# A change to a kernel

A Trainium2 kernel in raw Bass. Each change is traced through the code before it is run; then its result is given, and at the end why.

## The inputs

From the reference program:

~~~python
kernel_name = 'mk_seq_preln_d1_jaxref_r4_775e1c'
~~~

The reference program's inputs, by name, type and shape:

~~~text
L0_attn_x: float32 [16, 512, 256]
L0_attn_alpha: float32 []
L0_attn_Wq: float32 [256, 256]
L0_attn_bq: float32 [256]
L0_attn_Wk: float32 [256, 256]
L0_attn_bk: float32 [256]
L0_attn_Wv: float32 [256, 256]
L0_attn_bv: float32 [256]
L0_attn_W_o: float32 [16, 16, 16]
L0_attn_Wfc: float32 [256, 256]
L0_attn_bfc: float32 [256]
L0_ffn_W1: float32 [8, 256, 512]
L0_ffn_b1: float32 [8, 512]
L0_ffn_W3: float32 [8, 256, 512]
L0_ffn_b3: float32 [8, 512]
L0_ffn_W2: float32 [8, 512, 256]
L0_ffn_b2: float32 [8, 256]
L0_ffn_Wg: float32 [256, 8]
L0_ffn_bg: float32 [8]
L0_ffn_Wf: float32 [256, 256]
L0_ffn_bf: float32 [256]
~~~

## The kernel

This version passes the check below. Parts that the changes do not touch are left out, as marked.

~~~python
import numpy as np
import concourse.bass as bass
from concourse import mybir
from contextlib import ExitStack
F32 = mybir.dt.float32
F16 = mybir.dt.float16
BF16 = mybir.dt.bfloat16
I32 = mybir.dt.int32
U32 = mybir.dt.uint32
U16 = mybir.dt.uint16
ALU = mybir.AluOpType
ACT = mybir.ActivationFunctionType
AX = mybir.AxisListType
P = 128
B, S, D, H, HD = 16, 512, 256, 16, 16
MAX_W, MIN_W = 120, 24
HALF_MAX = MAX_W // 2
NT = S // P
NC = D // P
# ... lines 20 to 26 left out
HELD = 6
EPS = 1e-5
NE, HID, TOPK = 8, 512, 2
FT = 256
NB = FT // P
# ... lines 32 to 39 left out
M_TOKEN, M_GATES = 0, 2
USED = META
ROW = 2 * D + META
# ... lines 43 to 61 left out
def exists(b):
    return 0 <= b < B
def wait(eng, sem, value):
    if value <= 0:
        return
    eng.wait_ge(sem, value)
def after(eng, sem, value):
    if isinstance(value, int) and value <= 0:
        return
    eng.wait_ge(sem, value)
# ... lines 72 to 98 left out
        bank, _, value = job(stage, b, k)
        eng.wait_ge(s_full[bank], value)
def taken(eng, s_free, stage, b, k):
    if exists(b):
        bank, _, value = job(stage, b, k)
        eng.wait_ge(s_free[bank], value)
# ... lines 105 to 119 left out
def fill(nc, sp, io, kept, e, s_fill):
    at = sp.value_load(kept["table"][0:1, T_FILL, e:e + 1], min_val=e * REGION, max_val=e * REGION + TOKENS)
    for part in range(FILLS):
        sp.dma_start(io["routed"][bass.ds(at + part * FILL_ROWS, FILL_ROWS), :].rearrange("(p b) r -> p b r", p=P), kept["fill_rows"][:]).then_inc(s_fill, 16)
def build_setup(nc, io, keep):
    with ExitStack() as ctx:
        def sb(name, shape, dt=F32):
            return ctx.enter_context(nc.sbuf_tensor(name, shape, dt))
        def sem(name):
            return ctx.enter_context(nc.semaphore(name))
# ... lines 130 to 143 left out
        sg = sb("sg", [P, 8])
        dist_i = sb("dist_i", [P, WIN], I32)
        dist = sb("dist", [P, WIN])
        dneg = sb("dneg", [P, WIN])
# ... lines 148 to 153 stand in the diff
        token_i = sb("token_i", [P, NT], I32)
        p_w2f = ctx.enter_context(nc.psum_tensor("p_w2f", [P, 2, KC, D], F32))
        p_set = ctx.enter_context(nc.psum_tensor("p_set", [P, 4, 512], F32))
        T_BANK, ALL_BANK, WC_BANK, BIAS_BANK = range(4)
# ... lines 158 to 160 left out
        s_w2, s_w2f = [sem(f"s_w2in{e}") for e in range(EARLY)], [sem(f"s_w2fst{p}") for p in range(2)]
        s_ld, s_al, s_b2, s_rest = (sem(n) for n in ("s_ld", "s_al", "s_b2", "s_rest"))
        s_id, s_iota, s_mag, s_magt, s_diag, s_all, s_flu = (sem(n) for n in ("s_id", "s_iota", "s_mag", "s_magt", "s_diag", "s_all", "s_flu"))
        s_exp, s_exped, s_wf, s_wfc, s_b2a, s_b2p, s_b2c = (sem(n) for n in ("s_exp", "s_exped", "s_wfp", "s_wfc", "s_b2a", "s_b2p", "s_b2c"))
        s_wc, s_wcc, s_bias = sem("s_wc"), sem("s_wcc"), sem("s_bias")
        xt, xn, s_x, s_mv1, s_rs1, s_xn = (keep[n] for n in ("x_in", "xn", "s_x", "s_mv1", "s_rs1", "s_xn"))
# ... lines 167 to 169 left out
        def _(sp):
            def load_x(b):
                for t in range(NT):
                    sp.dma_start(xt[b][:, t, :], io["x"][b, P * t:P * t + P, :]).then_inc(s_x[b], 16)
# ... lines 174 to 181 left out
            sp.dma_start(alpha[:], io["alpha"].to_broadcast([P, 1])).then_inc(s_al, 16)
            for k in range(2):
                sp.dma_start(first2[:, k:k + 1], io["x"][0:1, S - 2 + k, 0:1].to_broadcast([P, 1])).then_inc(s_al, 16)
            sp.dma_start(wf[:], io["Wf"].rearrange("(c p) n -> p c n", p=P)).then_inc(s_b2, 16)
            sp.dma_start(b2_t[:], io["b2"]).then_inc(s_b2, 16)
# ... lines 187 to 193 stand in the diff
            load_x(1)
            sp.wait_ge(s_rest, 16 * REST)
        @block.gpsimd
        def _(pool):
            for name in ("ident", "ident_bf", "ident_h"):
# ... lines 199 to 201 left out
            nc.gpsimd.memset(keep["ones_bf"][:], 1.0)
# ... lines 203 to 207 left out
            for name in ("ident", "ident_bf", "ident_h"):
# ... lines 209 to 211 left out
            nc.gpsimd.affine_select(out=keep["before_bf"][:], in_=keep["ones_bf"][:], compare_op=ALU.is_gt, fill=0.0,
# ... lines 213 to 219 left out
            nc.gpsimd.tensor_scalar(keep["runs"][:], expert_i[:], float(REGION), -float(REGION), ALU.mult, ALU.add)
            nc.gpsimd.tensor_scalar(keep["region_row"][:], expert_i[:], float(REGION), -float(REGION), ALU.mult, ALU.add)
# ... lines 222 to 225 left out
        def _(act):
            def sigmoid_exp(k):
                act.wait_ge(s_exp, k + 1)
                nc.scalar.activation(sg[:, 4 * k + 1:4 * k + 2], sg[:, 4 * k:4 * k + 1], ACT.Exp, scale=-1.0).then_inc(s_exped, 1)
# ... lines 230 to 235 left out
            last.then_inc(s_xn, 1)
            sigmoid_exp(0)
            sigmoid_exp(1)
            for e in range(EARLY):
# ... lines 240 to 242 left out
                nc.scalar.activation(w2f[e % 2][:], p_w2f[:, e % 2], ACT.Copy).then_inc(s_wfc, 1)
# ... lines 244 to 248 left out
        def _(pe):
            pe.wait_ge(s_id, 1)
            pe.wait_ge(s_mag, 1)
            nc.tensor.transpose(p_set[0:MAG_COLS, T_BANK, 0:P], mag[:], keep["ident"][:]).then_inc(s_magt, 1)
# ... lines 253 to 255 left out
            nc.tensor.matmul(p_set[:, ALL_BANK, MAG_COLS:MAG_COLS + 2], ones[:], fluct[:], start=True, stop=True, skip_group_check=True).then_inc(s_all, 1)
# ... lines 257 to 267 left out
            for a in range(NC):
                last = nc.tensor.matmul(p_set[:, WC_BANK, D * a:D * a + D], wo_blocks[:, a, :], wfc[:, a, :], start=(a == 0), stop=True,
                                        skip_group_check=True)
# ... lines 271 to 280 left out
                last = nc.tensor.matmul(p_set[:, BIAS_BANK, 0:D], bv_wide[:, a, :], keep["wc"][:, a, :], start=(a == 0), stop=(a == NC - 1))
            last.then_inc(s_bias, 1)
        @block.vector
        def _(dve):
# ... lines 285 to 299 left out
            nc.vector.tensor_scalar(keep["var1"][:], keep["mv1"][:, :, 1], EPS, X_SCALE ** -2, ALU.add, ALU.mult).then_inc(s_mv1, 1)
# ... lines 301 to 322 left out
            nc.vector.tensor_scalar(mag_diag[:], keep["ident"][0:MAG_COLS, 0:MAG_COLS], mag_top[:], None, ALU.mult).then_inc(s_diag, 1)
# ... lines 324 to 361 left out
            for k, n in enumerate(("q", "k", "v")):
                nc.vector.scalar_tensor_tensor(keep[f"w{n}_lo"][:], w_in[n][:], mag_inv[:, k:k + 1], keep[f"w{n}_hi"][:],
                                               ALU.mult, ALU.subtract)
            dve.wait_ge(s_exped, 1)
            nc.vector.tensor_scalar(sg[:, 2:3], sg[:, 1:2], 1.0, None, ALU.add)
            nc.vector.tensor_scalar(sg[:, 3:4], p_set[:, ALL_BANK, MAG_COLS:MAG_COLS + 1], 1.0 / (B * D), None, ALU.mult)
            dve.drain()
            nc.vector.reciprocal(sg[:, 2:3], sg[:, 2:3])
            nc.vector.tensor_tensor(sg[:, 3:4], sg[:, 3:4], first2[:, 1:2], ALU.subtract)
            dve.drain()
            nc.vector.scalar_tensor_tensor(sg[:, 4:5], sg[:, 3:4], sg[:, 2:3], first2[:, 1:2], ALU.mult, ALU.add).then_inc(s_exp, 1)
            dve.wait_ge(s_b2, 32)
            nc.vector.tensor_copy(b2_all[:], b2_t[:, :, :, None].to_broadcast([P, NC, NE, P])).then_inc(s_b2a, 1)
            dve.wait_ge(s_rest, 16 * REST)
            nc.vector.tensor_copy(bv_wide[:], bv_cols[:, :, None].to_broadcast([P, NC, P]))
            dve.wait_ge(s_exped, 2)
            nc.vector.tensor_scalar(sg[:, 6:7], sg[:, 5:6], 1.0, None, ALU.add)
# ... lines 379 to 381 left out
            nc.vector.tensor_scalar(sg[:, 7:8], sg[:, 6:7], float(MAX_W - MIN_W), float(MIN_W), ALU.mult, ALU.add)
            dve.drain()
            nc.vector.tensor_scalar(keep["mask"][:], dist[:], sg[:, 7:8], NEG, ALU.is_gt, ALU.mult)
            dve.wait_ge(s_wc, 1)
            nc.vector.tensor_copy(keep["wc"][:].rearrange("p a d -> p (a d)"), p_set[:, WC_BANK, :]).then_inc(s_wcc, 1)
# ... lines 387 to 393 stand in the diff
        def sb(name, shape, dt=F32):
            return ctx.enter_context(nc.sbuf_tensor(name, shape, dt))
        def pb(name, shape, dt=F32):
            return ctx.enter_context(nc.psum_tensor(name, shape, dt))
        def sem(name):
            return ctx.enter_context(nc.semaphore(name))
        xt, xn, wf = keep["x_in"], keep["xn"], keep["wf"]
        x2 = sb("x2_sb", [P, NT, D])
        x2n = sb("x2n", [P, NT, D])
        rows = [sb(f"rows{p}", [P, NT, ROW], F16) for p in range(3)]
        xh = [sb(f"xh{p}", [P, NC, S], F16) for p in range(2)]
        xl = [sb(f"xl{p}", [P, NC, S], F16) for p in range(2)]
        qf = sb("qf", [P, 4, S])
        qk_hi = sb("qk_hi", [P, 4, S], F16)
        qk_lo = sb("qk_lo", [P, 4, S], F16)
# ... lines 409 to 414 left out
        m_rows = sb("m_rows", [Q, P], F16)
# ... lines 416 to 437 left out
        s_tab, s_mags, s_fill = sem("s_tab"), sem("s_mags"), sem("s_fill_first")
# ... lines 439 to 443 left out
        s_magw, s_magr, s_wsum = sem("s_magw"), sem("s_magr"), sem("s_wsum")
        s_wld, s_wmag, s_wall, s_winv, s_whi, s_wlo, s_wst = (
            sem(n) for n in ("s_wld", "s_wmag", "s_wall", "s_winv", "s_whi", "s_wlo", "s_wst"))
# ... lines 447 to 449 left out
        p_sh = pb("p_sh", [P, 2, 512])
        mag_dram = nc.dram_tensor("mag_dram", [NE, P, N_MATS], F32, kind="Internal").ap()
        qk_dram = nc.dram_tensor("qk_dram", [2, 2, NC, 2, 3, Q, S], F16, kind="Internal").ap()
        s_x, s_mv1, s_rs1, s_xn = (keep[n] for n in ("s_x", "s_mv1", "s_rs1", "s_xn"))
        s_w2, s_wfp, s_wfc, s_w2f = sem("s_w2_late"), sem("s_wfp_late"), sem("s_wfc_late"), [sem(f"s_w2f_late{p}") for p in range(2)]
        s_stage = [sem(f"s_stage{w}") for w in range(2)]
# ... lines 456 to 462 stand in the diff
        s_xh, s_qk = sem("s_xh"), sem("s_qk")
# ... lines 464 to 470 stand in the diff
        MROW_DMAS = 4
        HALF = PAIRS // 2
        STEPS = range(FIRST_STEP, LAST_STEP + 1)
        LATE = NE - EARLY
        w2_t = [t[:].rearrange("p a s -> p (a s)").rearrange("p (c h) -> p c h", c=NC) for t in (x2, x2n, xt2, att)]
        assert LATE == len(w2_t) and 2 * LATE == len(LATE_ROUNDS)
        @block.sync
        def _(sp):
# ... lines 479 to 481 left out
            def load_x(b):
                taken(sp, s_free, "D", b - HELD, 1)
                for t in range(NT):
                    sp.dma_start(xt[b % HELD][:, t, :], io["x"][b, P * t:P * t + P, :]).then_inc(s_x[b % HELD], 16)
# ... lines 486 to 491 left out
            def stack(b, gk, w):
                dst = (qs, ks)[w][b % 2]
                wait(sp, s_st, ROUNDS * (b - 2) + NK * gk + NK)
                sp.wait_ge(s_stage[w], 16 * STAGE_DMAS * (b + 1))
                for e in range(2):
                    src = qk_dram[b % 2, w, gk, e].rearrange("r (d h s) t -> (r d) h (s t)", d=HD, h=2)
                    sp.dma_start(dst[Q * e:Q * e + 3 * HD, :, :].rearrange("p (h g s) t -> p g h (s t)", h=2, g=2)[:, gk],
# ... lines 499 to 508 left out
            def store_max(b):
                taken(sp, s_free, "M", b, 0)
                for e in range(2):
                    p0 = Q * e + 3 * HD
                    for half in range(2):
# ... lines 514 to 520 stand in the diff
                stage(b, 0)
                load_x(b + 2)
                stage(b, 1)
                for gk in range(2):
                    for w in range(2):
                        stack(b, gk, w)
            for i in STEPS:
# ... lines 528 to 540 left out
                if stored_expert(i) is not None:
# ... lines 542 to 544 left out
                if stored_expert(i) is not None:
# ... lines 546 to 550 left out
                if i == B - 1:
                    sp.wait_ge(s_wst, 16 * (2 * N_MATS + 1) * NE)
                    for part in range(2):
                        sp.dma_start(keep["w_first"][part][:], io["w_split"][0, part].rearrange("p (k c) -> p k c", k=N_MATS)).then_inc(s_mags, 16)
# ... lines 555 to 560 left out
        def _(pool):
            def rstd(var, rs):
                return nc.gpsimd.tensor_tensor(rs[:], var[:], keep["neg_half"][:], ALU.pow)
            def norm(b):
                pool.wait_ge(s_mv1, b + 1)
                wait(pool, s_xn, b)
# ... lines 567 to 569 left out
            def split_qk(b, k):
                taken(pool, s_free, "QK", b, k)
                nc.gpsimd.tensor_tensor(qk_lo[:, k, :], qf[:, k, :], qk_hi[:, k, :], ALU.subtract).then_inc(s_qk, 1)
            def note(b):
                words = rows[b % 3][:, :, 2 * D:ROW]
                pool.wait_ge(s_ch, b + 1)
                nc.gpsimd.tensor_copy(words[:, :, M_TOKEN:M_TOKEN + 2].bitcast(I32)[:, :, 0], keep["token"][:])
                nc.gpsimd.tensor_copy(words[:, :, M_GATES:META].bitcast(F32), gates[:]).then_inc(s_noted, 1)
                pool.drain()
                nc.gpsimd.tensor_scalar(keep["token"][:], keep["token"][:], float(S), 0.0, ALU.add, ALU.add)
# ... lines 580 to 584 left out
                    nc.gpsimd.indirect_dma_start(out=io["routed"], out_offset=bass.IndirectOffsetOnAxis(
                        ap=slots[b % 3][:, j, t:t + 1], axis=0), in_=rows[b % 3][:, t, :].bitcast(U16), in_offset=None).then_inc(s_scat[b % 3], 16)
            def all_magnitudes(e):
                pool.wait_ge(s_wsum, e + 1)
                nc.gpsimd.tensor_tensor(w_all[:], w_sum[:], keep["half"][:], ALU.pow).then_inc(s_wall, 1)
# ... lines 590 to 606 stand in the diff
            for b in range(LEAD_BATCHES):
                if b:
                    norm(b)
                for k in range(4):
# ... lines 611 to 618 stand in the diff
                    low_rows(i - 2)
                if exists(i - 3) and i - 3 < PROMPT:
                    scatter(i - 3, 0)
                if exists(i - 2):
                    note(i - 2)
# ... lines 624 to 627 left out
                if stored_expert(i) is not None:
# ... lines 629 to 632 left out
                if stored_expert(i) is not None:
                    low_weights(stored_expert(i), 1)
                if exists(i + 3):
                    split_qk(i + 3, 3)
                if stored_expert(i) is not None:
                    low_weights(stored_expert(i), 2)
                if exists(i - 3) and i - 3 < PROMPT:
# ... lines 640 to 647 stand in the diff
                    for j in range(TOPK):
                        scatter(i - 2, j)
                if split_expert(i) is not None:
                    all_magnitudes(split_expert(i))
# ... lines 652 to 654 left out
        def _(act):
            def norm(b):
                act.wait_ge(s_rs1, b + 1)
                filled(act, s_full, "T", b - 1, 1)
                for t in range(NT):
                    last = nc.scalar.activation(xn[:, t, :], xt[b % HELD][:, t, :], ACT.Identity, bias=shift1[:, t:t + 1], scale=rs1[:, t:t + 1])
                last.then_inc(s_xn, 1)
            def second_norm(b):
                act.wait_ge(s_rs2, b + 1)
                filled(act, s_full, "G", b - 1, 1)
                wait(act, s_lo2, b)
                for t in range(NT):
                    last = nc.scalar.activation(x2n[:, t, :], x2[:, t, :], ACT.Identity, bias=shift2[:, t:t + 1], scale=rs2[:, t:t + 1])
                last.then_inc(s_x2n, 1)
            def transposed_hi(b, c):
# ... lines 670 to 673 left out
                nc.scalar.activation(xh[b % 2][:, c, :], p_sh[:, bank, :], ACT.Copy).then_inc(s_xh, 1)
            def scaled_qk(b, k):
                bank, _, full = job("QK", b, k)
                wait(act, s_qk, 4 * b + k - 3)
                wait(act, s_stage[k // 2], 16 * STAGE_DMAS * b)
                act.wait_ge(s_full[bank], full)
                nc.scalar.activation(qf[:, k, :], p_sh[:, bank, :], ACT.Identity, bias=keep["qk_bias"][:, k:k + 1],
                                     scale=unscale[:, k // 2:k // 2 + 1])
                nc.scalar.activation(qk_hi[:, k, :], p_sh[:, bank, :], ACT.Identity, bias=keep["qk_bias"][:, k:k + 1],
                                     scale=unscale[:, k // 2:k // 2 + 1]).then_inc(s_free[bank], 1)
            def scaled_values(b, k):
                if k == 0:
                    wait(act, s_pv, ROUNDS * (b - 2))
                bank, _, full = job("V", b, k)
                act.wait_ge(s_full[bank], full)
                nc.scalar.activation(v[b % 3][:, 4 * k:4 * k + 4, :, 0:HD].rearrange("p j u d -> p (j u) d"),
                                     p_sh[:, bank, :].rearrange("p (n d) -> p n d", d=HD), ACT.Copy, scale=unscale[:, 2:3]).then_inc(s_free[bank], 1)
            def exps(b, n):
# ... lines 692 to 694 left out
                wait(act, s_pv, r - 2)
                nc.scalar.activation(probs[r % 3][:, :, 0:hi - lo].rearrange("p (e s) w -> p e s w", e=2),
                                     p_exp[:, :, 0:2 * WIN].rearrange("p e (s w) -> p e s w", s=2)[:, :, :, 0:hi - lo],
                                     ACT.Exp, scale=unscale[:, 3:4]).then_inc(s_pr, 1)
            def maxima(b):
                bank, _, full = job("M", b, 0)
                act.wait_ge(s_full[bank], full)
                wait(act, s_mrow, 16 * MROW_DMAS * b)
                nc.scalar.activation(m_rows[:], p_sh[0:Q, bank, 0:P], ACT.Copy, scale=-1.0 / M_SCALE).then_inc(s_free[bank], 1)
            def gate_operand(b, c):
                bank, _, full = job("G", b, c)
                act.wait_ge(s_full[bank], full)
                nc.scalar.activation(xt2[:, c, :], p_sh[:, bank, :], ACT.Copy).then_inc(s_free[bank], 1)
            def logit_rows(b):
                bank, _, full = job("G", b, 2)
                act.wait_ge(s_full[bank], full)
                nc.scalar.activation(lg_rows[:], p_sh[:, bank, 0:P], ACT.Copy).then_inc(s_free[bank], 1)
            def high_rows(b):
                act.wait_ge(s_x2n, b + 1)
                wait(act, s_scat[b % 3], 128 * (b // 3))
                nc.scalar.activation(rows[b % 3][:, :, 0:D], x2n[:], ACT.Copy).then_inc(s_hi2, 1)
# ... lines 716 to 718 left out
            def keep_late(h):
                act.wait_ge(s_wfp, h + 1)
                wait(act, s_w2f[h % 2], 16 * (h // 2))
                nc.scalar.activation(out_t[:, h % 2, :], p_out[:, h % 2, :], ACT.Copy).then_inc(s_wfc, 1)
                act.wait_ge(s_wfc, h + 1)
                act.dma_start(io["w2f"][EARLY + h // 2, :, S * (h % 2):S * (h % 2) + S], out_t[:, h % 2, :]).then_inc(s_w2f[h % 2], 16)
            def load_weights(e, k):
                if k == 0:
                    wait(act, s_wlo, 3 * e)
# ... lines 728 to 735 left out
            def spread_magnitudes(e, k):
# ... lines 737 to 739 left out
                else:
                    act.wait_ge(s_magw, 16 * e + 16)
                    wait(act, s_wsum, e)
                    act.dma_start(w_rows[:], mag_dram[e].rearrange("(a q) k -> a q k", a=1).to_broadcast([P, P, N_MATS])).then_inc(s_magr, 16)
            def squares(e, k):
                if k == 0:
                    act.wait_ge(s_wld, 96 * e + 96)
                    wait(act, s_wst, 16 * (2 * N_MATS + 1) * e)
                nc.scalar.activation(w_hi[:, k, :], w_mat[:, k, :], ACT.Square, accum_out=w_mag[:, k:k + 1]).then_inc(s_wmag, 1)
            def scaled_weights(e, k):
# ... lines 750 to 754 left out
                nc.scalar.activation(w_hi[:, k, :], w_mat[:, k, :], ACT.Copy).then_inc(s_whi, 1)
            def gate_exp(b):
                act.wait_ge(s_lg, b + 1)
                nc.scalar.activation(ge[:], lg[:], ACT.Exp).then_inc(s_ge, 1)
# ... lines 759 to 807 left out
        def _(dve):
# ... lines 809 to 813 left out
            def second_stats(b):
# ... lines 815 to 818 left out
                wait(dve, s_rs2, b)
                nc.vector.tensor_scalar(less2[:], mv2[:, :, 0], -1.0, None, ALU.mult)
                nc.vector.tensor_scalar(var2[:], mv2[:, :, 1], EPS, X_SCALE ** -2, ALU.add, ALU.mult).then_inc(s_mv2, 1)
            def first_stats(b):
# ... lines 823 to 826 left out
                wait(dve, s_rs1, b)
                nc.vector.tensor_scalar(less1[:], mv1[:, :, 0], -1.0, None, ALU.mult)
                nc.vector.tensor_scalar(var1[:], mv1[:, :, 1], EPS, X_SCALE ** -2, ALU.add, ALU.mult).then_inc(s_mv1, 1)
            def norm_part_stats(b, tiles):
                dve.wait_ge(s_x[b % HELD], 16 * NT * (b // HELD + 1))
                part_stats(xt[b % HELD], st1, tiles)
            def transposed_lo(b, c):
                bank, _, _ = job("T", b, c)
                dve.wait_ge(s_xh, 2 * b + c + 1)
                nc.vector.tensor_tensor(xl[b % 2][:, c, :], p_sh[:, bank, :], xh[b % 2][:, c, :],
                                        ALU.subtract).then_inc(s_free[bank], 1)
# ... lines 838 to 849 left out
            def row_max(r):
# ... lines 851 to 854 left out
                dve.wait_ge(s_sc, r + 1)
# ... lines 856 to 867 left out
            def divide(b, gk):
# ... lines 869 to 872 left out
                nc.vector.tensor_tensor(att_t.rearrange("p (c h d) -> p h c d", h=2, d=HD), blocks[:, :, :, 0:HD],
                                        sums[:, :, :, None].to_broadcast([P, 2, S // 32, HD]), ALU.mult)
            def turn_back(b, gk):
                dve.drain()
# ... lines 877 to 883 stand in the diff
                nc.vector.tensor_tensor(x2[:, 2 * k:2 * k + 2, :], p_sh[:, bank, :].rearrange("p (t d) -> p t d", t=2),
                                        xt[b % HELD][:, 2 * k:2 * k + 2, :], ALU.add).then_inc(s_free[bank], 1)
            def logits(b):
                bank, _, full = job("G", b, 3)
                dve.wait_ge(s_full[bank], full)
                nc.vector.scalar_tensor_tensor(lg[:], p_sh[:, bank, 0:P].rearrange("p (t e) -> p t e", t=NT)[:, :, 0:NE], 1.0 / X_SCALE,
                                               keep["bg_row"][:, None, :].to_broadcast([P, NT, NE]), ALU.mult, ALU.add).then_inc(s_free[bank], 1)
# ... lines 891 to 893 left out
                nc.vector.tensor_tensor(lg[:], lg[:], over_experts(gm), ALU.subtract).then_inc(s_lg, 1)
            def softmax_gates(b):
                dve.wait_ge(s_ge, b + 1)
                nc.vector.tensor_reduce(out=gs[:], in_=ge[:], axis=AX.X, op=ALU.add)
# ... lines 898 to 900 left out
                wait(dve, s_noted, b)
                nc.vector.tensor_tensor(gates[:], ge[:], over_experts(gs), ALU.mult)
            def choose(b, j):
# ... lines 904 to 909 left out
                nc.vector.tensor_tensor(pick[:], one[j][:], keep["expert_row"][:, None, :].to_broadcast([P, NT, NE]), ALU.mult)
# ... lines 911 to 915 left out
                if j == 0:
                    nc.vector.scalar_tensor_tensor(others[:], one[0][:], -2.0, gates[:], ALU.mult, ALU.add)
                else:
                    nc.vector.tensor_tensor(chosen[:], one[0][:], one[1][:], ALU.add).then_inc(s_ch, 1)
            def place(b):
# ... lines 921 to 927 left out
                nc.vector.tensor_tensor(runs[:], p_sh[:, bank, NT * NE:NT * NE + NE], runs[:], ALU.add).then_inc(s_free[bank], 1)
# ... lines 929 to 931 left out
                wait(dve, s_scat[b % 3], 128 * (b // 3))
# ... lines 933 to 1043 left out
        def _(pe):
            def shared(stage, b, k):
                bank, free, _ = job(stage, b, k)
                wait(pe, s_free[bank], free)
# ... lines 1048 to 1053 left out
                    last = nc.tensor.transpose(p_sh[:, bank, P * t:P * t + P], src[:, t, P * c:P * c + P], keep["ident"][:])
# ... lines 1055 to 1079 left out
            def masked_scores(scores, n, left, right, depth):
# ... lines 1081 to 1088 left out
                for s in range(2):
                    for e in range(2):
                        for half in range(2):
                            pr, rows_of = HALF * half + 2 * gk + s, slice(Q * e, Q * e + depth)
                            last = nc.tensor.matmul(scores[Q * half:Q * half + Q, e, WIN * s:WIN * s + hi - lo],
                                                    left[rows_of, pr, Q * k:Q * k + Q], right[rows_of, pr, lo:hi], start=False, stop=True,
                                                    tile_position=(Q * e, Q * half), skip_group_check=True)
                return last
            def score_for_max(r):
# ... lines 1098 to 1100 left out
                wait(pe, s_mx, r - 1 if r <= ROUNDS else r)
                masked_scores(max_buffer(r, p_max, p_exp), n, qs[b % 2], ks[b % 2], 3 * HD).then_inc(s_sc, 1)
            def score_for_exp(b, n):
                if n == 0:
                    pe.wait_ge(s_mrow, 16 * MROW_DMAS * (b + 1))
                    wait(pe, s_mx, ROUNDS)
                wait(pe, s_pr, ROUNDS * b + n)
                masked_scores(p_exp, n, ks[b % 2], qs[b % 2], 3 * HD + 1).then_inc(s_st, 1)
            def weigh_values(r):
# ... lines 1110 to 1113 left out
                if r % ROUNDS == 0:
                    for j in range(2):
                        taken(pe, s_free, "V", b, j)
                if k == 0:
                    wait(pe, s_taken, 2 * (2 * b + gk))
                pe.wait_ge(s_pr, r + 1)
                for g in range(4):
                    for half in range(2):
                        rows_of = slice(Q * half, Q * half + Q)
                        last = nc.tensor.matmul(p_out[32 * g:32 * g + 32, half, lo:hi], v[b % 3][rows_of, k, 4 * gk + g, :],
                                                probs[r % 3][rows_of, g, 0:hi - lo], start=(k == 0), stop=(k == NK - 1),
                                                tile_position=(Q * half, 32 * g), skip_group_check=True)
                last.then_inc(s_pv, 1)
            def transpose_max(b):
                bank = shared("M", b, 0)
                pe.wait_ge(s_mx, ROUNDS * b + ROUNDS)
# ... lines 1130 to 1141 stand in the diff
                if half == 0:
                    pe.wait_ge(s_w2, 16 * LATE)
                wait(pe, s_wfc, h - 1)
                for k in (2 * half, 2 * half + 1):
                    for c in range(NC):
                        last = nc.tensor.matmul(p_out[:, half, D * (k % 2):D * (k % 2) + D], w2_t[n][:, c, P * k:P * k + P], wf[:, c, :],
                                                start=(c == 0 and k % 2 == 0), stop=(c == NC - 1), skip_group_check=True)
                last.then_inc(s_wfp, 1)
            def gate_logits(b):
                bank = shared("G", b, 2)
                for c in range(NC):
                    taken(pe, s_free, "G", b, c)
                for c in range(NC):
                    for t in range(NT):
                        last = nc.tensor.matmul(p_sh[GW * t:GW * t + GW, bank, 0:P], keep["wg"][:, c, :], xt2[:, c, P * t:P * t + P],
                                                start=(c == 0), stop=(c == NC - 1), tile_position=(0, GW * t), skip_group_check=True)
                last.then_inc(s_full[bank], 1)
            def turn_logits(b):
                bank = shared("G", b, 3)
                taken(pe, s_free, "G", b, 2)
                nc.tensor.transpose(p_sh[:, bank, 0:P], lg_rows[:], keep["ident"][:]).then_inc(s_full[bank], 1)
            def rank(b):
                bank = shared("R", b, 0)
                pe.wait_ge(s_ch, b + 1)
                flat = chosen[:].rearrange("p t e -> p (t e)")
                for t in range(NT):
                    nc.tensor.matmul(p_sh[:, bank, NT * NE:NT * NE + NE], keep["ones_bf"][:], chosen[:, t, :], start=(t == 0), stop=(t == NT - 1))
                for shift in range(1, NT):
                    nc.tensor.matmul(p_sh[:, bank, NE * shift:NE * NT], keep["ones_bf"][:], flat[:, 0:NE * (NT - shift)], start=(shift == 1), stop=False,
                                     skip_group_check=True)
                nc.tensor.matmul(p_sh[:, bank, 0:NT * NE], keep["before_bf"][:], flat, start=False, stop=True,
                                 skip_group_check=True).then_inc(s_full[bank], 1)
            for b in range(LEAD_BATCHES):
                for c in range(NC):
                    transposes("T", b, c, xn, s_xn)
# ... lines 1177 to 1180 left out
            for i in STEPS:
                for n in range(ROUNDS):
                    r = max_round(i, n)
                    if r is not None:
# ... lines 1185 to 1188 left out
                    if r is not None:
# ... lines 1190 to 1195 left out
                    if exists(i + 3):
                        if n in (2, 3):
                            transposes("T", i + 3, n - 2, xn, s_xn)
                        if n in QK_SLOTS:
                            project(i + 3, QK_SLOTS.index(n))
                    if exists(i - 1):
                        if n in (4, 5):
                            output(i - 1, n - 4)
                        if n in (10, 11):
                            transposes("G", i - 1, n - 10, x2n, s_x2n)
# ... lines 1206 to 1209 left out
                    if exists(i - 2) and n == 12:
                        rank(i - 2)
                    if i == FIRST_STEP and n in LATE_ROUNDS:
                        late_product(LATE_ROUNDS.index(n))
# ... lines 1214 to 1220 stand in the diff
    def sb(name, shape, dt=F32):
        return ctx.enter_context(nc.sbuf_tensor(name, shape, dt))
    for n in ("q", "k", "v"):
        keep[f"w{n}_hi"] = sb(f"w{n}_hi", [P, NC, D], F16)
        keep[f"w{n}_lo"] = sb(f"w{n}_lo", [P, NC, D], F16)
# ... lines 1226 to 1232 stand in the diff
    keep["region_row"] = sb("region_row", [P, NE])
    keep["ident_bf"] = sb("ident_bf", [P, P], BF16)
    keep["mask"] = sb("mask", [P, WIN], BF16)
    keep["neg_half"] = sb("neg_half", [P, NT])
# ... lines 1237 to 1239 left out
    keep["qs"] = [sb(f"qs{p}", [P, PAIRS, S], F16) for p in range(2)]
    keep["ks"] = [sb(f"ks{p}", [P, PAIRS, S], F16) for p in range(2)]
# ... lines 1242 to 1244 left out
    keep["x_in"] = [sb(f"x_in{p}", [P, NT, D]) for p in range(HELD)]
# ... lines 1246 to 1248 left out
        keep[name] = sb(name, [P, NT])
    keep["s_x"] = [ctx.enter_context(nc.semaphore(f"s_x{p}")) for p in range(HELD)]
    for name in ("s_mv1", "s_rs1", "s_xn"):
        keep[name] = ctx.enter_context(nc.semaphore(name))
def build_experts(nc, io, kept):
    with ExitStack() as ctx:
        def sb(name, shape, dt=F32):
            return ctx.enter_context(nc.sbuf_tensor(name, shape, dt))
        def pb(name, shape, dt=F32):
            return ctx.enter_context(nc.psum_tensor(name, shape, dt))
        def sem(name):
            return ctx.enter_context(nc.semaphore(name))
        w = [kept["w_first"]] + [[sb(f"w_{n}{e}", [P, N_MATS, MAT], F16) for n in ("hi", "lo")] for e in range(1, NE)]
        columns, opener = sb("columns", [P, 2, NC, FT], U16), sb("opener", [1, 2], U16)
        words = sb("words", [P, NB, USED], U16)
        tokens, tick = sb("tokens", [P, NB, 2], U16), sb("tick", [P, NB + 1])
        xt = sb("xt_parts", [P, 2, NC, FT], F16)
# ... lines 1266 to 1268 left out
        h = [sb(f"h_{n}", [P, KC, FT], F16) for n in ("hi", "lo")]
        y = sb("y", [P, NB, D])
        yw = sb("yw", [P, NB, D])
        p_h = pb("p_h", [P, KC, 2, FT])
        p_y = pb("p_y", [P, NB, D])
        s_w = [sem(f"s_w{e}") for e in range(NE)]
# ... lines 1275 to 1280 stand in the diff
        assert KC == 4
        XT_PARTS = 1
        def load_count(eng, e):
            return eng.value_load(kept["table"][0:1, T_COUNT, e:e + 1], min_val=MIN_TILES, max_val=MAX_TILES)
        def load_first(eng, e):
            return eng.value_load(kept["table"][0:1, T_FIRST, e:e + 1], min_val=MIN_TILES * e, max_val=MAX_TILES * e)
        def load_last(eng, e):
            return eng.value_load(kept["table"][0:1, T_LAST, e:e + 1], min_val=MIN_TILES * (e + 1) - 1, max_val=MAX_TILES * (e + 1) - 1)
        def tiles(eng, body):
            for e in range(NE):
                body(e, load_last(eng, e - 1) if e else None, e - 1)
                count, first = load_count(eng, e), load_first(eng, e)
                with eng.Fori(0, count - 1) as j:
                    body(e, first + j, e)
            return load_last(eng, NE - 1)
        @block.sync
        def _(sp):
            def weights(e):
                for part in range(2):
                    sp.dma_start(w[e][part][:], io["w_split"][e, part].rearrange("p (k c) -> p k c", k=N_MATS)).then_inc(s_w[e], 16)
            def load(at, g):
                after(sp, s_tc, g)
                sp.dma_start(opener[:], io["routed"][bass.ds(at, 1), 0:2]).then_inc(s_rows, 16)
                sp.dma_start_transpose(columns[:].rearrange("p a c f -> p (a c) f"), io["routed"][bass.ds(at, FT), 0:2 * D]).then_inc(s_rows, 16)
            for e in range(NE):
# ... lines 1306 to 1308 left out
                if e + 1 < NE:
                    fill(nc, sp, io, kept, e + 1, s_fill)
# ... lines 1311 to 1314 left out
            last_tile = load_last(sp, NE - 1)
            load(0, last_tile + 1)
        @block.tensor
        def _(pe):
            def hidden(e, p, m):
                if m == 0:
                    pe.wait_ge(s_tc, XT_PARTS if p is None else XT_PARTS * p + 2 * XT_PARTS)
# ... lines 1322 to 1329 left out
            def result(e, g, m):
                if m == 0:
                    after(pe, s_y, g)
                if m % 2 == 0:
                    pe.wait_ge(s_lo, 2 * g + m // 2 + 1)
                for b in range(NB):
                    for n, (a, v) in enumerate(((0, 0), (0, 1), (1, 0))):
                        last = nc.tensor.matmul(p_y[:, b, :], h[a][:, m, P * b:P * b + P], w[e][v][:, 2, D * m:D * m + D],
                                                start=(m == 0 and n == 0 and b % 2 == 0), stop=(m == KC - 1 and n == 2),
                                                skip_group_check=True)
                if m % 2:
                    last.then_inc(s_r, 1)
            def body(e, p, before):
                if e and before != e:
# ... lines 1344 to 1346 left out
                if p is not None:
                    result(before, p, 0)
                hidden(e, p, 2)
                hidden(e, p, 3)
                if p is not None:
                    for m in range(1, KC):
                        result(before, p, m)
            last_tile = tiles(pe, body)
            for m in range(KC):
                result(NE - 1, last_tile, m)
        @block.scalar
        def _(act):
            def first_factor(e, g, m):
                act.wait_ge(s_h, KC * g + m + 1)
                nc.scalar.activation(t1[m][:], p_h[:, m % KC, 0, :], ACT.Identity, bias=kept["b13"][:, 0, e, m:m + 1],
                                     scale=kept["undo"][:, e:e + 1]).then_inc(s_t1, 1)
            def silu(g, q):
# ... lines 1364 to 1379 stand in the diff
                first_factor(e, g, 1)
                if p is not None:
                    load_words(at, p)
                silu(g, 0)
                first_factor(e, g, 2)
# ... lines 1385 to 1391 stand in the diff
                count, first = load_count(act, e), load_first(act, e)
                with act.Fori(0, count - 1) as j:
                    body(e, first + j, e, e * REGION + j * FT)
# ... lines 1395 to 1401 stand in the diff
                dve.wait_ge(s_rows, 32 * g + 32)
                after(dve, s_h, KC * g)
                nc.vector.tensor_copy(xt[:], columns[:].bitcast(F16)).then_inc(s_tc, 1)
            def product(e, g, m):
                dve.wait_ge(s_t1, KC * g + m + 1)
                nc.vector.scalar_tensor_tensor(t3[m // 2][:, m % 2, :], p_h[:, m % KC, 1, :], kept["b13"][:, 1, e, m:m + 1], t1[m][:],
                                               ALU.add, ALU.mult).then_inc(s_p, 1)
            def split(e, g, p, q):
                dve.wait_ge(s_silu, 2 * g + q + 1)
                if p is not None:
                    dve.wait_ge(s_r, 2 * p + q + 1)
                nc.vector.tensor_scalar(h[0][:, 2 * q:2 * q + 2, :], hf[q][:], kept["h_scale"][:, e:e + 1], None, ALU.mult)
                dve.drain()
                nc.vector.scalar_tensor_tensor(h[1][:, 2 * q:2 * q + 2, :], hf[q][:], kept["h_scale"][:, e:e + 1], h[0][:, 2 * q:2 * q + 2, :],
                                               ALU.mult, ALU.subtract).then_inc(s_lo, 1)
            def take_result(e, g):
                dve.wait_ge(s_r, 2 * g + 2)
# ... lines 1419 to 1424 stand in the diff
                product(e, g, 1)
                product(e, g, 2)
                copy_columns(g + 1)
                product(e, g, 3)
                split(e, g, p, 0)
# ... lines 1430 to 1437 stand in the diff
                g = 0 if p is None else p + 1
                if head:
                    for b in range(NB):
                        after(pool, s_sc[b], 16 * g)
# ... lines 1442 to 1447 stand in the diff
                        ap=tokens[:, b, :].bitcast(I32), axis=0), in_=yw[:, b, :], in_offset=None,
                        bounds_check=TOKENS - 1, oob_is_err=False, compute_op=ALU.add).then_inc(s_sc[b], 16)
            nc.gpsimd.memset(tick[:], 0.0)
            pool.drain()
            for e in range(NE):
                body(load_last(pool, e - 1) if e else None, True)
                count, first = load_count(pool, e), load_first(pool, e)
                with pool.Fori(0, count - 1) as j:
                    body(first + j, False)
            last_tile = load_last(pool, NE - 1)
            for b in range(NB):
                pool.wait_ge(s_sc[b], 16 * last_tile + 16)
def build_routing_kept(nc, ctx, keep):
    def sb(name, shape, dt=F32):
        return ctx.enter_context(nc.sbuf_tensor(name, shape, dt))
    keep["b_mag"] = sb("b_mag", [P, 2, NE])
    keep["w_first"] = [sb(f"w_first_{n}", [P, N_MATS, MAT], F16) for n in ("hi", "lo")]
# ... lines 1465 to 1473 left out
def build_program(nc, io):
# ... lines 1475 to 1477 left out
    io["w_split"] = nc.dram_tensor("w_split", [NE, 2, P, N_MATS * MAT], F16, kind="Internal").ap()
    io["w_mags"] = nc.dram_tensor("w_mags", [NE, P, N_MATS], F32, kind="Internal").ap()
    with ExitStack() as ctx:
        kept = build_kept(nc, ctx)
        build_routing_kept(nc, ctx, kept)
# ... lines 1483 to 1535 left out
~~~

## The check

Each version is built for the chip and then run in the instruction-level simulator with its race detector on. The run must end, and the outputs must be finite and agree with the reference within bounds. A version can fail by a data race, a semaphore race, a deadlock, NaN or inf, wrong values, a read of memory that it has not written, or a refusal by the build. The simulator fills memory that was never written with NaN and refuses most reads of bytes that still belong to an earlier tile.

## Change 1, to the kernel above

~~~diff
--- before.py
+++ after.py
@@ -148,6 +148,8 @@
         expert_i = sb("expert_i", [P, NE], I32)
         bv_cols = sb("bv_cols", [P, NC])
         bv_wide = sb("bv_wide", [P, NC, P])
+        bfc_row = sb("bfc_row", [P, D])
+        bias_left, bias_part = sb("bias_left", [P, D]), sb("bias_part", [P, D], BF16)
         w2f = [sb(f"w2f{p}", [P, KC, D]) for p in range(2)]
         b2_t = sb("b2_t", [P, NC, NE])
         b2_all = sb("b2_all", [P, NC, NE, P])
@@ -187,7 +189,7 @@
             sp.dma_start(wfc[:], io["Wfc"].rearrange("(c p) n -> p c n", p=P)).then_inc(s_rest, 16)
             sp.dma_start(wo_blocks[:], io["W_o"]).then_inc(s_rest, 16)
             sp.dma_start(bv_cols[:], io["bv"]).then_inc(s_rest, 16)
-            for n, dst in (("bfc", keep["bfc_row"]), ("bf", keep["bf_row"])):
+            for n, dst in (("bfc", bfc_row), ("bf", keep["bf_half"])):
                 sp.dma_start(dst[:], io[n].rearrange("(a n) -> a n", a=1).to_broadcast([P, D])).then_inc(s_rest, 16)
             sp.dma_start(keep["bg_row"][:], io["bg"].rearrange("(a n) -> a n", a=1).to_broadcast([P, 8])).then_inc(s_rest, 16)
             sp.dma_start(keep["wg"][:], io["Wg"]).then_inc(s_rest, 16)
@@ -387,7 +389,21 @@
             dve.wait_ge(s_b2p, 1)
             nc.vector.tensor_copy(keep["b2_rows"][:], p_w2f[:].rearrange("p a k d -> p (a k) d"))
             dve.wait_ge(s_bias, 1)
-            nc.vector.tensor_tensor(keep["bfc_row"][:], p_set[:, BIAS_BANK, 0:D], keep["bfc_row"][:], ALU.add)
+            nc.vector.tensor_tensor(bias_left[:], p_set[:, BIAS_BANK, 0:D], bfc_row[:], ALU.add)
+            nc.vector.tensor_scalar(keep["bf_half"][:], keep["bf_half"][:], 0.5, None, ALU.mult)
+            dve.drain()
+            for part in range(3):
+                nc.vector.tensor_copy(bias_part[:], bias_left[:])
+                dve.drain()
+                if part == 0:
+                    nc.vector.tensor_scalar(keep["bias3"][:, 0, :], bias_part[:], keep["ident"][:, 0:1], None, ALU.mult)
+                else:
+                    nc.vector.scalar_tensor_tensor(keep["bias3"][:, 0, :], bias_part[:], keep["ident"][:, part:part + 1], keep["bias3"][:, 0, :],
+                                                   ALU.mult, ALU.add)
+                if part < 2:
+                    nc.vector.tensor_tensor(bias_left[:], bias_left[:], bias_part[:], ALU.subtract)
+                dve.drain()
+            nc.vector.tensor_copy(keep["bias3"][:, 1, :], keep["bias3"][:, 0, :])
             dve.drain()
 def build_attention(nc, io, keep):
     with ExitStack() as ctx:
@@ -456,7 +472,7 @@
         s_stack = [[sem(f"s_stack{gk}{p}") for p in range(2)] for gk in range(2)]
         s_mrow = sem("s_mrow")
         s_x2st, s_scat = sem("s_x2st"), [sem(f"s_scat{p}") for p in range(3)]
-        s_lg, s_ge, s_ch, s_xo = sem("s_lg"), sem("s_ge"), sem("s_ch"), sem("s_xo")
+        s_lg, s_ge, s_ch = sem("s_lg"), sem("s_ge"), sem("s_ch")
         s_mv2, s_rs2, s_x2n = sem("s_mv2"), sem("s_rs2"), sem("s_x2n")
         s_full = [sem(f"s_full{p}") for p in range(2)]
         s_free = [sem(f"s_free{p}") for p in range(2)]
@@ -464,7 +480,7 @@
         s_sc, s_mx = sem("s_sc"), sem("s_mx")
         s_st, s_pr, s_pv = sem("s_st"), sem("s_pr"), sem("s_pv")
         s_placed, s_noted = sem("s_placed"), sem("s_noted")
-        s_att, s_res, s_hi2, s_lo2 = sem("s_att"), sem("s_res"), sem("s_hi2"), sem("s_lo2")
+        s_att, s_hi2, s_lo2 = sem("s_att"), sem("s_hi2"), sem("s_lo2")
         s_taken = sem("s_taken")
         block = ctx.enter_context(nc.Block())
         STACK_DMAS, STAGE_DMAS = 4, 6
@@ -514,7 +530,7 @@
                         sp.dma_start(qs[b % 2][p0:p0 + 1, HALF * half:HALF * half + HALF, :].rearrange("a g (k q) -> a (g k) q", q=Q),
                                      m_rows[Q // 2 * e:Q // 2 * e + Q // 2, Q * half:Q * half + Q]).then_inc(s_mrow, 16)
             def store(b):
-                sp.wait_ge(s_xo, b + 1)
+                taken(sp, s_free, "D", b, 1)
                 for t in range(NT):
                     sp.dma_start(io["out"][b, P * t:P * t + P, :], x2[:, t, :]).then_inc(s_x2st, 16)
             for b in range(LEAD_BATCHES):
@@ -590,17 +606,11 @@
             def low_weights(e, k):
                 pool.wait_ge(s_whi, 3 * e + k + 1)
                 nc.gpsimd.tensor_tensor(w_lo[:, k, :], w_mat[:, k, :], w_hi[:, k, :], ALU.subtract).then_inc(s_wlo, 1)
-            def residual_bias(b):
-                pool.wait_ge(s_xn, b + 1)
-                nc.gpsimd.tensor_tensor(xt[b % HELD][:], xt[b % HELD][:], keep["bfc_row"][:, None, :].to_broadcast([P, NT, D]), ALU.add).then_inc(s_res, 1)
             def second_norm(b):
                 pool.wait_ge(s_mv2, b + 1)
                 rstd(var2, rs2)
                 pool.drain()
                 nc.gpsimd.tensor_tensor(shift2[:], less2[:], rs2[:], ALU.mult).then_inc(s_rs2, 1)
-            def residual_out(b):
-                pool.wait_ge(s_x2n, b + 1)
-                nc.gpsimd.tensor_tensor(x2[:], x2[:], keep["bf_row"][:, None, :].to_broadcast([P, NT, D]), ALU.add).then_inc(s_xo, 1)
             def low_rows(b):
                 pool.wait_ge(s_hi2, b + 1)
                 nc.gpsimd.tensor_tensor(rows[b % 3][:, :, D:2 * D], x2n[:], rows[b % 3][:, :, 0:D], ALU.subtract).then_inc(s_lo2, 1)
@@ -611,8 +621,6 @@
                     split_qk(b, k)
             norm(2)
             for i in STEPS:
-                if exists(i):
-                    residual_bias(i)
                 if exists(i - 1):
                     pool.wait_ge(s_att, 2 * i)
                 if exists(i - 2):
@@ -640,8 +648,6 @@
                     scatter(i - 3, 1)
                 if exists(i):
                     pool.wait_ge(s_att, 2 * i + 1)
-                if exists(i - 1):
-                    residual_out(i - 1)
                 if exists(i + 4):
                     norm(i + 4)
                 if exists(i - 2) and i - 2 >= PROMPT:
@@ -877,7 +883,7 @@
                 nc.vector.transpose(att[:, gk, :], att_t).then_inc(s_att, 1)
             def residual(b, k):
                 if k == 0:
-                    dve.wait_ge(s_res, b + 1)
+                    wait(dve, s_x2n, b)
                     wait(dve, s_x2st, 16 * NT * b)
                 bank, _, full = job("D", b, k)
                 dve.wait_ge(s_full[bank], full)
@@ -1130,12 +1136,14 @@
                 nc.tensor.transpose(p_sh[:, bank, 0:P], mx[:, b % 2, :], keep["ident"][:]).then_inc(s_full[bank], 1)
             def output(b, k):
                 bank = shared("D", b, k)
+                nc.tensor.matmul(p_sh[:, bank, :], keep["ones_bf"][:], keep["bias3"][:].rearrange("p t d -> p (t d)"), start=True, stop=False,
+                                 skip_group_check=True)
                 if k == 0:
                     pe.wait_ge(s_att, 2 * b + 2)
                 for t in (2 * k, 2 * k + 1):
                     for a in range(NC):
                         last = nc.tensor.matmul(p_sh[:, bank, D * (t % 2):D * (t % 2 + 1)], att[:, a, P * t:P * t + P],
-                                                keep["wc"][:, a, :], start=(a == 0), stop=(a == NC - 1))
+                                                keep["wc"][:, a, :], start=False, stop=(a == NC - 1), skip_group_check=True)
                 last.then_inc(s_full[bank], 1)
             def late_product(h):
                 n, half = h // 2, h % 2
@@ -1214,7 +1222,7 @@
 def build_kept(nc, ctx):
     def sb(name, shape, dt=F32):
         return ctx.enter_context(nc.sbuf_tensor(name, shape, dt))
-    keep = {"ident": sb("ident", [P, P]), "ident_h": sb("ident_h", [P, P], F16), "bf_row": sb("bf_row", [P, D]),
+    keep = {"ident": sb("ident", [P, P]), "ident_h": sb("ident_h", [P, P], F16), "bf_half": sb("bf_half", [P, D]),
             "runs": sb("runs", [P, NE]), "expert_row": sb("expert_row", [P, NE])}
     return keep
 def build_attention_kept(nc, ctx, keep):
@@ -1226,7 +1234,7 @@
     keep["wc"] = sb("wc", [P, NC, D])
     keep["wg"] = sb("wg", [P, NC, GW])
     keep["bg_row"] = sb("bg_row", [P, 8])
-    keep["bfc_row"] = sb("bfc_row", [P, D])
+    keep["bias3"] = sb("bias3", [P, 2, D], BF16)
     keep["before_bf"] = sb("before_bf", [P, P], BF16)
     keep["ones_bf"] = sb("ones_bf", [P, P], BF16)
     keep["token"] = sb("token", [P, NT])
@@ -1275,6 +1283,7 @@
         s_fill, s_rows, s_words, s_tc = sem("s_fill"), sem("s_rows"), sem("s_words"), sem("s_tc")
         s_h, s_t1, s_p, s_silu, s_lo = (sem(n) for n in ("s_h13", "s_t1", "s_prod", "s_silu", "s_hlo"))
         s_r, s_y, s_yw, s_tick = sem("s_result"), sem("s_y"), sem("s_yw"), sem("s_tick")
+        s_tok = sem("s_tok")
         s_sc = [sem(f"s_ysc{b}") for b in range(NB)]
         block = ctx.enter_context(nc.Block())
         MAX_TILES = TOKENS // FT
@@ -1364,16 +1373,14 @@
                 act.wait_ge(s_p, KC * g + 2 * q + 2)
                 nc.scalar.activation(hf[q][:], t3[q][:], ACT.Silu).then_inc(s_silu, 1)
             def load_words(at, g):
+                after(act, s_tok, NB * g)
                 after(act, s_yw, NB * g)
                 act.dma_start(words[:], io["routed"][bass.ds(at, FT), 2 * D:2 * D + USED].rearrange("(b p) r -> p b r", p=P)).then_inc(s_words, 16)
-            def weighted(e, g):
+            def take_tokens(g):
                 act.wait_ge(s_words, 16 * g + 16)
-                act.wait_ge(s_y, g + 1)
                 for b in range(NB):
                     after(act, s_sc[b], 16 * g)
-                    nc.scalar.activation(tokens[:, b, :], words[:, b, M_TOKEN:M_TOKEN + 2], ACT.Copy)
-                    nc.scalar.activation(yw[:, b, :], y[:, b, :], ACT.Copy,
-                                         scale=words[:, b, M_GATES + 2 * e:M_GATES + 2 * e + 2].bitcast(F32)).then_inc(s_yw, 1)
+                    nc.scalar.activation(tokens[:, b, :], words[:, b, M_TOKEN:M_TOKEN + 2], ACT.Copy).then_inc(s_tok, 1)
             def body(e, p, before, at):
                 g = 0 if p is None else p + 1
                 first_factor(e, g, 0)
@@ -1385,7 +1392,7 @@
                 first_factor(e, g, 3)
                 silu(g, 1)
                 if p is not None:
-                    weighted(before, p)
+                    take_tokens(p)
             at = None
             for e in range(NE):
                 body(e, load_last(act, e - 1) if e else None, e - 1, at)
@@ -1395,7 +1402,7 @@
                 at = e * REGION + count * FT - FT
             last_tile = load_last(act, NE - 1)
             load_words(at, last_tile)
-            weighted(NE - 1, last_tile)
+            take_tokens(last_tile)
         @block.vector
         def _(dve):
             def copy_columns(g):
@@ -1419,6 +1426,13 @@
                 after(dve, s_yw, NB * g)
                 nc.vector.scalar_tensor_tensor(y[:], p_y[:], kept["undo2"][:, e:e + 1],
                                                kept["b2_rows"][:, e, None, :].to_broadcast([P, NB, D]), ALU.mult, ALU.add).then_inc(s_y, 1)
+            def weigh(e, g):
+                dve.drain()
+                dve.wait_ge(s_words, 16 * g + 16)
+                for b in range(NB):
+                    after(dve, s_sc[b], 16 * g)
+                    nc.vector.scalar_tensor_tensor(yw[:, b, :], y[:, b, :], words[:, b, M_GATES + 2 * e:M_GATES + 2 * e + 2].bitcast(F32),
+                                                   kept["bf_half"][:], ALU.mult, ALU.add).then_inc(s_yw, 1)
             def body(e, p, before):
                 g = 0 if p is None else p + 1
                 product(e, g, 0)
@@ -1430,8 +1444,12 @@
                 if p is not None:
                     take_result(before, p)
                 split(e, g, p, 1)
+                if p is not None:
+                    weigh(before, p)
             copy_columns(0)
-            take_result(NE - 1, tiles(dve, body))
+            last_tile = tiles(dve, body)
+            take_result(NE - 1, last_tile)
+            weigh(NE - 1, last_tile)
         @block.gpsimd
         def _(pool):
             def body(p, head):
@@ -1442,6 +1460,7 @@
                 for b in range(NB):
                     if p is not None:
                         pool.wait_ge(s_tick, NB * p + b + 1)
+                    pool.wait_ge(s_tok, NB * g + b + 1)
                     pool.wait_ge(s_yw, NB * g + b + 1)
                     nc.gpsimd.tensor_tensor(tick[:, b:b + 1], tick[:, NB:NB + 1], tick[:, NB:NB + 1], ALU.add).then_inc(s_tick, 1)
                     nc.gpsimd.indirect_dma_start(out=io["out"].rearrange("b s d -> (b s) d"), out_offset=bass.IndirectOffsetOnAxis(
~~~

### Trace

1. The hunks, in order.
- Setup: new SBUF `bfc_row`, `bias_left` (F32), `bias_part` (BF16), each [P, D].
- Setup SP: `bfc` lands in `bfc_row`, `bf` in `keep["bf_half"]`, on `s_rest`.
- Setup DVE: bias sum into `bias_left`, `bf_half` halved, three bf16 parts placed in `bias3` [P, 2, D].
- Attention: `s_xo` and `s_res` removed.
- `store(b)` waits on `taken(sp, s_free, "D", b, 1)` in place of `s_xo >= b + 1`.
- Pool: `residual_bias`, `residual_out` and their calls removed.
- `residual(b, 0)` waits on `s_x2n >= b` in place of `s_res >= b + 1`.
- `output`: a bias matmul with `start=True` opens `p_sh[:, bank, :]`; the rest use `start=False`.
- Kept: `bf_row` becomes `bf_half`, `bfc_row` becomes `bias3`.
- Experts: new `s_tok`; ACT only copies `tokens`; the weighting moves to DVE `weigh`; the scatter also waits on `s_tok`.

2. Setup DVE. `bfc_row` and `bf_half` are written by the DMAs on `s_rest`, whose number is unchanged, and DVE passes `dve.wait_ge(s_rest, 16 * REST)` before the new lines. `bias_left` is written, then `dve.drain()`. In each part: copy to `bias_part`, drain, then the `bias3` write and, in parts 0 and 1, the subtraction, both of which only read `bias_part`, then drain. The Trainium skill, "VectorE: DVE Perf Modes", warns that a same-engine read after a write is not safe unaided; each such pair here has an explicit drain. The `bf_half` multiply follows an instruction on other tensors. The first instruction has one PSUM input; all SBUF inputs start at partition 0; `ident[:, part:part + 1]` is one fp32 pointer scalar. Part 0 writes all 128 partitions of `bias3[:, 0, :]` before part 1 reads them.

3. Bias values. Column `part` of `ident` is 1 on partition `part` alone, so `bias3` holds part 0, 1, 2 on partitions 0, 1, 2 and zero elsewhere. Each is already a bf16 value, so the store is exact. `ones_bf` [128, 128] against `bias3` as [128, 512] sums the three parts into 512 fp32 columns, one 2 KiB bank. The Trainium skill, "PSUM — Partial Sum Buffer", states that a first matmul clears the bits of the bank, then sets them on what it writes; this one writes all 512 columns and four quadrants, so the four `start=False` matmuls add. The bias matmul comes after `shared("D", b, k)`, which waits on `s_free[bank]`. The sum x + attention + bias is unchanged.

4. Removed waits. With `residual_bias` goes `s_xn >= b + 1`, which guarded Pool's write to `xt`; that write is gone. Is `xt[b % 6]` loaded when `residual` reads it? DVE waited on `s_x` for that batch in its statistics, and the reload is held by `taken(sp, s_free, "D", b - HELD, 1)`. With `residual_out` goes `s_x2n >= b + 1`, which kept `store(b)` behind ACT's read of `x2`. Both are reads now. The next write, `residual(b + 1, 0)`, waits `s_x2n >= b + 1` and `s_x2st >= 64 * (b + 1)`: for batch 1 these are 1 and 64, for batch 15 they are 15 and 960. Both readers are covered.

5. `store(b)`. It waits for the free count of job ("D", b, 1), raised by `residual(b, 1)`, which writes `x2[:, 2:4, :]`. Is `x2[:, 0:2, :]`, written by `residual(b, 0)` and signalled on its own bank's semaphore, covered? The Trainium skill, "PSUM — Partial Sum Buffer", states that the VectorE queue is strict FIFO and that an increment attached to an instruction fires at its completion. The earlier write went through the same queue ahead of it, and `load_x` rests on the same count. The lines of `job` are left out. `store(b)` may now issue earlier, which shortens a wait and adds no cycle; the SP loop lines are left out.

6. Does `s_x2n >= b` block DVE? `second_norm(b - 1)` on ACT needs `s_rs2`, `s_full` of G(b − 2) and `s_lo2 >= b - 1`. The old chain already demanded it: `s_x2st >= 64 * b` needed `store(b - 1)`, which needed `s_xo`, which needed `s_x2n >= b`. The new wait is implied by the old one.

7. `bf_half`. Each token is scattered `TOPK` = 2 times and each `yw` row adds 0.5·bf, total bf. Filler rows also gain `bf_half`; their fate rests on `bounds_check=TOKENS - 1, oob_is_err=False` and on the token words in `fill_rows`, whose writer is left out.

8. Experts, tile g, NB = 2. `load_words(g)` waits `s_tok >= 2g`, `s_yw >= 2g`: both readers of tile g − 1's `words` are done. `take_tokens(g)` waits `s_words >= 16g + 16` and `s_sc[b] >= 16g`, then raises `s_tok` to 2g + 2. `weigh(g)` has the same two waits, so `yw[:, b, :]` is not rewritten under scatter g − 1. `y` is written by `take_result(g)`, and `weigh` opens with `dve.drain()`. The next `take_result(g + 1)` waits `s_yw >= 2g + 2`, raised by `weigh(g)` earlier on DVE. The removed `s_y >= g + 1` wait guarded ACT's read of `y`, now absent; PE still uses `s_y`. Pool waits `s_tok` and `s_yw` at 2g + b + 1: 1, 2 for tile 0; 11, 12 for tile 5. Only one engine raises each.

9. Cycles. Body with p = 0, g = 1: ACT runs `load_words(0)` with zero waits skipped or met, ends with `take_tokens(0)`; DVE ends with `weigh(0)`, needing `s_words >= 16`. Body p = 1: ACT's `load_words(1)` needs `s_yw >= 2` from `weigh(0)`, which follows `split(e, 1, 0, 1)`; that needs `s_silu >= 4` from `silu(1, 1)` in ACT's previous body. `weigh(1)` needs scatter 0, which needs `s_tok >= 2` and `s_yw >= 2`, both from the previous bodies. Tail, last tile L: `load_words(L)` needs `weigh(L - 1)` from the final body; then `take_tokens(L)`, `take_result(L)`, `weigh(L)` follow. Every wait points backwards.

10. Operands and space. In `weigh`, `y`, `bf_half` and the bitcast gate start at partition 0; the gate sits at U16 offset 2 + 2e, the same 4-byte view ACT used. `bias3` is 1024 B per partition, equal to the old `bfc_row`. Setup grows by 2560 B; its total cannot be formed from the printed lines. One semaphore is added, two removed.

11. Forecast. No fault is certain on any printed line. Possible ones, in order: setup space, then the read of `x2[:, 0:2, :]` in `store(b)`, the riskiest new access, ordered by `taken(sp, s_free, "D", b, 1)` on the later DVE instruction. The overwrite of `x2` is closed by `wait(dve, s_x2n, b)` and `wait(dve, s_x2st, 16 * NT * b)`. The version is expected to pass.

Verdict before the run: it passes the check (chance of passing: 80 in 100).

### Result

The version passed the check. It also gave the right result on a Trainium2 chip.

## Why change 1 passed

A near version failed with a data race:

~~~text
RaceCondition: Single-core race (core 0)
WRITE(y) without proper synchronization with prior op READ(y) which is DVE instruction #2141, but this WRITE is only synchronized with DVE instructions through #2140.
Prior Instruction I-23287 : DVE TensorScalarPtr wait:S[s_ysc0]>=R[DVE_tmp_23280] out=[dt.float32@yw_set:[[512, 128], [1, 256]]] in=[dt.float32@y_set:[[512, 128], [1, 256]], dt.float32@words_set+8:[[18, 128], [1, 1]], dt.float32@bf_half_set:[[256, 128], [1, 256]]] op0=AluOpType.mult reverse0=False op1=AluOpType.add reverse1=False apply_transpose=False is_tensor_scalar_addr=False is_scalar_tensor_tensor=True is_tensor_tensor_scan=False negate_second_output=False  update:S[s_yw]++1
[cut]
~~~

From that version to this one:

~~~diff
--- before.py
+++ after.py
@@ -1424,9 +1424,10 @@
             def take_result(e, g):
                 dve.wait_ge(s_r, 2 * g + 2)
+                after(dve, s_yw, NB * g)
                 nc.vector.scalar_tensor_tensor(y[:], p_y[:], kept["undo2"][:, e:e + 1],
                                                kept["b2_rows"][:, e, None, :].to_broadcast([P, NB, D]), ALU.mult, ALU.add).then_inc(s_y, 1)
             def weigh(e, g):
+                dve.drain()
                 dve.wait_ge(s_words, 16 * g + 16)
-                dve.drain()
                 for b in range(NB):
                     after(dve, s_sc[b], 16 * g)
~~~

The change moves the weighting from ACT to DVE, so `y` is now written and read on one engine. `weigh(g)` reads `y[:, b, :]` and `take_result(g + 1)` overwrites all of `y`. The line that keeps this right is `after(dve, s_yw, NB * g)` in `take_result`. It stood in the earlier kernel for ACT's reads. It still works because both `weigh` instructions carry `.then_inc(s_yw, 1)`. For tile 1 it waits for 2, the count raised by `weigh(0)`. Between two bodies the `dve.drain()` in `split(e, g, p, 0)` also stands between the reads and the write. At the tail it does not: `take_result(NE - 1, last_tile)` follows `weigh` of the tile before with no `split` between them, and there this wait alone orders the pair.

The near version lacks that line. Its message names a WRITE(y) against a prior READ(y), DVE instruction #2141, with the write synchronized only through #2140. The prior instruction, I-23287, writes `yw_set`, reads `y_set`, `words_set+8` and `bf_half_set`, waits on `s_ysc0` and raises `s_yw`: it is `weigh` for b = 0. The writer's text is cut; `take_result` is the only printed write to `y`. Synchronization that ends just before the first read of `weigh` fits the tail, where no drain follows that `weigh` before the write.

The rule comes from the message: the checker does not take DVE queue order as ordering a write after a read, and the version with the wait on `s_yw` between them passed. The Trainium skill, "VectorE: DVE Perf Modes", measures a stale same-engine read after a write; it does not say that a write after a read does harm on the chip (not run). The `dve.drain()` precedes both reads in either position, so its move does not bear on this pair.

The trace in hindsight. Step 8 decided it: it set `s_yw >= 2g + 2` in `take_result(g + 1)` against the reads of `weigh(g)`, the pair that the near version left open at the last tile. Neither step 8 nor step 9 noted that the tail is the one place where no drain backs this wait. Step 11 ranked `store(b)` as the riskiest access and did not name this one. The result settles setup space, which grew by 1024 + 1024 + 512 = 2560 B, and the checker accepted the read of `x2[:, 0:2, :]` behind `taken(sp, s_free, "D", b, 1)`. Steps 5 and 7 rested on left-out lines: `job`, the SP loop and the writer of `fill_rows`. The right values in the simulator and on the chip show that filler rows did not disturb `out` for these inputs.

To carry over. When a change moves the reader of a buffer onto the engine that also writes it in raw Bass, check that the next write still waits for a count that shows the read complete, such as one on the semaphore that the reader raises, or follows a drain placed after the read; the checker does not accept DVE queue order for a write after a read.
